# A change to a kernel

A Trainium2 kernel in raw Bass. Each change is traced through the code before it is run; then its result is given, and at the end why.

## The inputs

From the reference program:

~~~python
kernel_name = 'mk_sandwich_d1_jaxref_r4_2120cc'
_drawn_inputs = setup_inputs
def setup_inputs(seed: int=0):
    np.random.seed(seed)
    _w = jnp.asarray
    def _L0_attn_setup():
        import jax, jax.numpy as jnp
        import numpy as np
        DIM = 512
        HIDDEN = 1024
        BATCH = 4
        SEQ = 512
        key = jax.random.key(seed)
        ks = jax.random.split(key, 4)
        scale_in = 1.0 / np.sqrt(DIM)
        scale_out = 1.0 / np.sqrt(HIDDEN)
        return {'x': jax.random.normal(ks[0], (BATCH, SEQ, DIM), dtype=jnp.float32), 'W_in': jax.random.normal(ks[1], (HIDDEN, DIM), dtype=jnp.float32) * scale_in, 'b_in': jnp.zeros((HIDDEN,), dtype=jnp.float32), 'W_out': jax.random.normal(ks[2], (DIM, HIDDEN), dtype=jnp.float32) * scale_out, 'b_out': jnp.zeros((DIM,), dtype=jnp.float32), 'gamma': jnp.ones((HIDDEN,), dtype=jnp.float32), 'beta': jnp.zeros((HIDDEN,), dtype=jnp.float32)}
    _L0_attn_in = _L0_attn_setup()
    def _L0_ffn_setup():
        import jax, jax.numpy as jnp
        import numpy as np
        B, S, H, I = (1, 64, 512, 1536)
        def _quantized_matmul(x, w, scale):
            wq = w.astype(jnp.float8_e4m3fn).astype(x.dtype)
            y = jnp.einsum('bsi,io->bso', x, wq)
            return y * scale
        key = jax.random.key(seed)
        ks = jax.random.split(key, 7)
        return {'x': jax.random.normal(ks[0], (B, S, H), dtype=jnp.float32), 'gate_w': jax.random.normal(ks[1], (H, I), dtype=jnp.float32) * 0.02, 'up_w': jax.random.normal(ks[2], (H, I), dtype=jnp.float32) * 0.02, 'down_w': jax.random.normal(ks[3], (I, H), dtype=jnp.float32) * 0.02, 'gate_scale': jax.random.uniform(ks[4], (I,), dtype=jnp.float32, minval=0.5, maxval=1.5), 'up_scale': jax.random.uniform(ks[5], (I,), dtype=jnp.float32, minval=0.5, maxval=1.5), 'down_scale': jax.random.uniform(ks[6], (H,), dtype=jnp.float32, minval=0.5, maxval=1.5)}
    _L0_ffn_in = _L0_ffn_setup()
    _d = {'L0_attn_x': _L0_attn_in['x'], 'L0_attn_W_in': _L0_attn_in['W_in'], 'L0_attn_b_in': _L0_attn_in['b_in'], 'L0_attn_W_out': _L0_attn_in['W_out'], 'L0_attn_b_out': _L0_attn_in['b_out'], 'L0_attn_gamma': _L0_attn_in['gamma'], 'L0_attn_beta': _L0_attn_in['beta'], 'L0_ffn_gate_w': _L0_ffn_in['gate_w'], 'L0_ffn_up_w': _L0_ffn_in['up_w'], 'L0_ffn_down_w': _L0_ffn_in['down_w'], 'L0_ffn_gate_scale': _L0_ffn_in['gate_scale'], 'L0_ffn_up_scale': _L0_ffn_in['up_scale'], 'L0_ffn_down_scale': _L0_ffn_in['down_scale']}
    _x0 = _d['L0_attn_x']
    _d['L0_attn_x'] = jax.random.normal(jax.random.fold_in(jax.random.key(seed), 1), (2, 1024, 512), dtype=_x0.dtype)
    del _x0
    return _d
def setup_inputs(seed=0):
    import zlib
    import numpy as np
    out = dict(_drawn_inputs(seed))
    spreads = {'L0_attn_b_in': (0.0, 0.1),
     'L0_attn_b_out': (0.0, 0.1),
     'L0_attn_gamma': (1.0, 0.2),
     'L0_attn_beta': (0.0, 0.1)}
    factors = {}
    for name, (base, spread) in spreads.items():
        noise = np.random.default_rng([zlib.crc32(name.encode()), seed]).standard_normal(out[name].shape)
        drawn = base * np.exp(spread * noise) if base else spread * noise
        out[name] = jnp.asarray(drawn.astype(out[name].dtype))
    for name, factor in factors.items():
        out[name] = (out[name] * factor).astype(out[name].dtype)
    return out
~~~

## The kernel

This version passes the check below. Parts that the changes do not touch are left out, as marked.

~~~python
from contextlib import ExitStack
import concourse.bass as bass
from concourse import mybir
P = 128
F32 = mybir.dt.float32
F32R = mybir.dt.float32r
I32 = mybir.dt.int32
ALU = mybir.AluOpType
ACT = mybir.ActivationFunctionType
AX_X = mybir.AxisListType.X
LN_EPS = 1e-5
EXPONENT_BITS = 0x7F800000
LEAST_NORMAL = 2.0 ** -6
ROUNDING_CONSTANT = 1.5 * 2.0 ** 20
E4M3FN_OVERFLOW = 464.0
HUGE = 1e38
class Queue:
    def __init__(self):
        self.items = {"sync": [], "tensor": [], "vector": [], "scalar": [], "gpsimd": []}
        self.added = 0
    def add(self, engine, slot, emit, rank=1):
        self.added += 1
        self.items[engine].append((slot, rank, self.added, emit))
    def emit(self, engine, eng, n):
        for _, _, _, emit in sorted(self.items[engine], key=lambda item: item[:3]):
            emit(eng, n)
def take(eng, sem, count=1):
    eng.wait_ge(sem, count)
    eng.sem_inc(sem, -count)
def pass_on(eng, sem):
    eng.sem_inc(sem, 1)
def recurrent_sandwich_kernel(nc, x, w_in_t, w_out_t, b_in, beta, gamma, b_out, gate_w, up_w, down_w,
                              gate_scale, up_scale, down_scale, identity, out):
    batch, seq, dim = x.shape
    hidden = w_in_t.shape[1]
    inner = gate_w.shape[1]
    KD = dim // P
    KH = hidden // P
    KI = inner // P
    T = 128
    NB = seq // T
    CH = KH * batch
    TOK = batch * T
    SLICES = 4
    TS = T // SLICES
    HALF = dim // 2
# ... lines 47 to 49 left out
    with ExitStack() as ctx:
        def sb(name, shape, dt=F32):
            return ctx.enter_context(nc.sbuf_tensor(name, shape, dt))
        def ps(name, shape):
            return ctx.enter_context(nc.psum_tensor(name, shape, F32))
        def sem(name):
            return ctx.enter_context(nc.semaphore(name))
# ... lines 57 to 60 left out
        down_q = sb("down_q", [P, KI, dim], F32R)
# ... lines 62 to 72 left out
        RAW = 3
# ... lines 74 to 83 left out
        NP = len(pieces)
        peaks = sb("peaks", [P, NP])
        guard = sb("guard", [P, 4])
        x_in = sb("x_in", [P, batch, dim])
        x_norm_t = sb("x_norm_t", [P, KD, TOK])
        u_rows = sb("u_rows", [P, CH, T])
        pairs = sb("pairs", [P, T, CH, 2])
        states = sb("states", [P, CH, T])
        x_res = sb("x_res", [P, batch, dim])
        y = sb("y", [P, batch, dim])
        x1 = sb("x1", [P, batch, dim])
        x1_norm = sb("x1_norm", [P, batch, dim])
        x1_hi = sb("x1_hi", [P, KD, TOK], F32R)
        x1_lo = sb("x1_lo", [P, KD, TOK], F32R)
        NF = 3
# ... lines 99 to 101 left out
        fused_hi = sb("fused_hi", [P, NF, TOK], F32R)
        fused_lo = sb("fused_lo", [P, NF, TOK], F32R)
# ... lines 104 to 109 left out
        wide = [ps(f"wide{i}", [P, 512]) for i in range(4)]
        NG = 3
        gate_up = [ps(f"gate_up{i}", [P, 2, TOK]) for i in range(NG)]
# ... lines 113 to 121 left out
        s_pool_self = sem("s_pool_self")
# ... lines 123 to 139 left out
        s_pairs_u = sem("s_pairs_u")
        s_preact = sem("s_preact")
        s_state = sem("s_state")
# ... lines 143 to 146 left out
        s_wide_free = [sem(f"s_wide_free{i}") for i in range(4)]
        s_gate_up_free = [sem(f"s_gate_up_free{i}") for i in range(NG)]
        s_y_psum = sem("s_y_psum")
        s_x_res = sem("s_x_res")
        s_x_res_free = sem("s_x_res_free")
        s_y_norm = sem("s_y_norm")
        s_x1 = sem("s_x1")
        s_x1_norm = sem("s_x1_norm")
# ... lines 155 to 163 left out
        s_fused_split = sem("s_fused_split")
        s_fused_split_free = sem("s_fused_split_free")
        s_z_psum = sem("s_z_psum")
        s_z_norm = sem("s_z_norm")
        s_out_ready = sem("s_out_ready")
        s_out_stored = sem("s_out_stored")
        def ln_stats(q, slot, w, src, b):
            for half in range(2):
                def halves(eng, n, half=half):
                    eng.bn_stats(stats[w][:, b, half, :], src[:, b, half * HALF:(half + 1) * HALF]).then_inc(
                        s_self[w], 1)
                q.add("vector", slot + half, halves)
            def aggregate(eng, n):
                take(eng, s_self[w], 2)
                eng.bn_aggr(mean_var[w][:, b, :], stats[w][:, b, :, :].rearrange("p h s -> p (h s)")).then_inc(
                    s_mv[w], 1)
            q.add("vector", slot + 2, aggregate)
            def root(eng, n):
                take(eng, s_mv[w])
                eng.tensor_scalar(var_eps[w][:, b:b + 1], mean_var[w][:, b, 1:2], LN_EPS, 1.0, ALU.add,
                                  ALU.mult).then_inc(s_pool_self, 1)
                take(eng, s_pool_self)
                eng.tensor_tensor(rstd[w][:, b:b + 1], var_eps[w][:, b:b + 1], minus_half[:, 0:1],
                                  ALU.pow).then_inc(s_rstd[w], 1)
            q.add("gpsimd", slot + 2, root)
        def ln_apply(eng, w, dst, src, b):
            take(eng, s_rstd[w])
            return eng.tensor_scalar(dst[:, b, :], src[:, b, :], mean_var[w][:, b, 0:1], rstd[w][:, b:b + 1],
                                     ALU.subtract, ALU.mult)
        def setup(q):
            def loads(eng, n):
                eng.dma_start(x_in[:, :, :], x_blocks[0]).then_inc(s_x_in, 16)
                eng.dma_start(ident[:, :], identity).then_inc(s_ident_in, 16)
                eng.dma_start(cols[:, 0, :], b_in).then_inc(s_small_in, 16)
# ... lines 198 to 235 left out
        LAST_POOL_PIECE = max(i for i in range(NP) if by_pool(i))
# ... lines 237 to 240 left out
            def load(eng, n):
                take(eng, s_raw_free[r])
                eng.dma_start(raw[:, r, :], src).then_inc(s_raw_in[r], 16)
# ... lines 244 to 291 left out
        def before(q, at, load_next, first=False):
            for b in range(batch):
                if b == 0:
                    def arrived(eng, n):
                        take(eng, s_x_in, 16)
                    q.add("vector", at["ln1"], arrived)
                ln_stats(q, at["ln1"] + 3 * b, "x", x_in, b)
            for b in range(batch):
                def norm(eng, n, b=b):
                    ln_apply(eng, "x", x_in, x_in, b).then_inc(s_x_norm, 1)
                q.add("vector", at["ln1"] + 10 + 2 * b, norm)
            if load_next is not None:
                def load(eng, n):
                    take(eng, s_x_in_free)
                    if isinstance(n, int):
                        src = x_blocks[load_next(n)]
                    else:
                        src = x_blocks[bass.ds(load_next(n), 1)].rearrange("o t b d -> (o t) b d")
                    eng.dma_start(x_in[:, :, :], src).then_inc(s_x_in, 16)
                q.add("sync", at["t1"] + 5, load)
            for b in range(batch):
                bank = 2 + b
                def transposes(eng, n, b=b, bank=bank):
                    if first and b == 0:
                        take(eng, s_ident_in, 16)
                    take(eng, s_x_norm)
                    take(eng, s_wide_free[bank])
                    for k in range(KD):
                        ins = eng.transpose(wide[bank][:, k * P:(k + 1) * P], x_in[:, b, k * P:(k + 1) * P],
                                            ident[:, :])
                    ins.then_inc(s_t1, 1)
                q.add("tensor", at["t1"] + b, transposes)
                for half in range(2):
                    def copy(eng, n, b=b, bank=bank, half=half):
                        if half == 0:
                            take(eng, s_t1)
                            if b == 0:
                                take(eng, s_x_norm_t_free)
                            if b == batch - 1:
                                pass_on(eng, s_x_in_free)
                        ks = slice(half * KD // 2, (half + 1) * KD // 2)
                        ins = eng.copy(x_norm_t[:, ks, b * P:(b + 1) * P],
                                       wide[bank][:, half * HALF:(half + 1) * HALF].rearrange(
                                           "p (k t) -> p k t", t=P))
                        if half == 1:
                            ins.then_inc(s_x_norm_t, 1)
                    q.add("scalar", at["t1"] + 3 + 2 * b + half, copy)
            for m in range(KH // 2):
                bank = m % 2
                def project(eng, n, m=m, bank=bank):
                    if m == 0:
                        if first:
                            take(eng, s_w_in_in, 16)
                        take(eng, s_x_norm_t, batch)
                        for b in range(batch):
                            pass_on(eng, s_wide_free[2 + b])
                    take(eng, s_wide_free[bank])
                    for jj in range(2):
                        j = 2 * m + jj
                        for k in range(KD):
                            ins = eng.matmul(wide[bank][:, jj * TOK:(jj + 1) * TOK],
                                             w_in_sb[:, k, j * P:(j + 1) * P], x_norm_t[:, k, :],
                                             start=(k == 0), stop=(k == KD - 1))
                    ins.then_inc(s_u_psum, 1)
                q.add("tensor", at["u"] + 7 * m, project)
                for jj in range(2):
                    def add_bias(eng, n, m=m, bank=bank, jj=jj):
                        j = 2 * m + jj
                        if jj == 0:
                            take(eng, s_u_psum)
                            if m == 0:
                                take(eng, s_u_rows_free)
                            if m == KH // 2 - 1:
                                pass_on(eng, s_x_norm_t_free)
                        ins = eng.activation(u_rows[:, j * batch:(j + 1) * batch, :].rearrange("p b t -> p (b t)"),
                                             wide[bank][:, jj * TOK:(jj + 1) * TOK], ACT.Identity,
                                             bias=u_bias[:, j:j + 1])
                        if jj == 1:
                            ins.then_inc(s_wide_free[bank] if m < KH // 2 - 1 else s_u_rows, 1)
                    q.add("scalar", at["u"] + 7 * (m + 1) + jj, add_bias)
            def relay_u(eng, n):
                take(eng, s_u_rows)
                pass_on(eng, s_wide_free[(KH // 2 - 1) % 2])
            q.add("gpsimd", at["pairs"], relay_u)
        def place_u(q, slot, s):
            def place(eng, n):
                ts = slice(s * TS, (s + 1) * TS)
                ins = eng.tensor_scalar(pairs[:, ts, :, 1].rearrange("p t c -> p c t"), u_rows[:, :, ts], 0.0, 1.0,
                                          ALU.add, ALU.mult)
                if s < SLICES - 1:
                    ins.then_inc(s_pairs_u, 1)
                else:
                    ins.then_inc(s_pool_self, 1)
                    take(eng, s_pool_self)
                    pass_on(eng, s_pairs_u)
                    pass_on(eng, s_u_rows_free)
            q.add("gpsimd", slot, place)
        def recurrence(q):
            for t in range(T):
                def pre_activation(eng, n, t=t):
                    if t:
                        eng.wait_ge(s_state, t)
                    if t % TS == 0:
                        if t:
                            pass_on(eng, s_slice_done)
                        take(eng, s_pairs_u)
                    eng.tensor_tensor_scan(preact[:, t % 2, :, :].rearrange("p c k -> p (c k)"),
                                           factors[:, :, :].rearrange("p c k -> p (c k)"),
                                           pairs[:, t, :, :].rearrange("p c k -> p (c k)"), 0.0, ALU.mult,
                                           ALU.add).then_inc(s_preact, 1)
                q.add("vector", t, pre_activation, rank=-2)
                def state(eng, n, t=t):
                    if t % TS == 0:
                        take(eng, s_slice_copied)
                    eng.wait_ge(s_preact, t + 1)
                    eng.activation(pairs[:, (t + 1) % T, :, 0], preact[:, t % 2, :, 1], ACT.Tanh).then_inc(s_state, 1)
                q.add("scalar", t, state, rank=-1)
            def end_vector(eng, n):
                take(eng, s_state, T)
                pass_on(eng, s_slice_done)
            q.add("vector", T, end_vector, rank=2)
            q.add("scalar", T, lambda eng, n: eng.sem_inc(s_preact, -T), rank=2)
        def copy_states(q, slot, s):
            def collect(eng, n):
                take(eng, s_slice_done)
                if s == 0:
                    take(eng, s_states_free)
                first, last = s * TS + 1, (s + 1) * TS + 1
                end = min(last, T)
                ins = eng.tensor_scalar(states[:, :, first - 1:end - 1],
                                        pairs[:, first:end, :, 0].rearrange("p t c -> p c t"), 0.0, 1.0, ALU.add,
                                        ALU.mult)
                if last > T:
                    ins = eng.tensor_scalar(states[:, :, T - 1:T],
                                            pairs[:, 0:1, :, 0].rearrange("p t c -> p c t"), 0.0, 1.0, ALU.add,
                                            ALU.mult)
                    ins.then_inc(s_pool_self, 1)
                    take(eng, s_pool_self)
                    pass_on(eng, s_states)
                    pass_on(eng, s_slice_copied)
                else:
                    ins.then_inc(s_slice_copied, 1)
            q.add("gpsimd", slot, collect)
        def after(q, at, first=False):
            def load_residual(eng, n):
                take(eng, s_x_res_free)
                if isinstance(n, int):
                    src = x_blocks[n - 1]
                else:
                    src = x_blocks[bass.ds(n - 1, 1)].rearrange("o t b d -> (o t) b d")
                eng.dma_start(x_res[:, :, :], src).then_inc(s_x_res, 16)
            q.add("sync", 0, load_residual)
            for b in range(batch):
                start = at["y"] + 15 * b
                def project(eng, n, b=b):
                    if b == 0:
                        if first:
                            take(eng, s_w_out_in, 16)
                        take(eng, s_states)
                    take(eng, s_wide_free[b])
                    for j in range(KH):
                        ins = eng.matmul(wide[b][:, :], states[:, j * batch + b, :], w_out_sb[:, j, :],
                                         start=(j == 0), stop=(j == KH - 1))
                    ins.then_inc(s_y_psum, 1)
                q.add("tensor", start, project)
                for half in range(2):
                    def add_bias(eng, n, b=b, half=half):
                        hs = slice(half * HALF, (half + 1) * HALF)
                        if half == 0:
                            take(eng, s_y_psum)
                            if b == batch - 1:
                                pass_on(eng, s_states_free)
                        eng.tensor_tensor(y[:, b, hs], wide[b][:, hs], b_out_rows[:, hs],
                                          ALU.add).then_inc(s_self["y"], 1)
                    q.add("vector", start + 16 + half, add_bias)
                def free_bank(eng, n, b=b):
                    take(eng, s_self["y"], 2)
                    pass_on(eng, s_wide_free[b])
                q.add("vector", start + 18, free_bank)
                ln_stats(q, start + 18, "y", y, b)
                def norm(eng, n, b=b):
                    ln_apply(eng, "y", y, y, b).then_inc(s_y_norm, 1)
                q.add("vector", start + 24, norm)
                def residual(eng, n, b=b):
                    take(eng, s_y_norm)
                    if b == 0:
                        take(eng, s_x_res, 16)
                    eng.tensor_tensor(x1[:, b, :], y[:, b, :], x_res[:, b, :], ALU.add).then_inc(s_x1, 1)
                q.add("gpsimd", start + 24, residual)
                def arrived(eng, n, b=b):
                    take(eng, s_x1)
                    if b == batch - 1:
                        pass_on(eng, s_x_res_free)
                q.add("vector", start + 28, arrived)
                ln_stats(q, start + 28, "r", x1, b)
                def norm2(eng, n, b=b):
                    take(eng, s_x1_norm_free)
                    ln_apply(eng, "r", x1_norm, x1, b).then_inc(s_x1_norm, 1)
                q.add("vector", start + 34, norm2)
                bank = 2 + b
                t2 = at["t2"][b]
                def transposes(eng, n, b=b, bank=bank):
                    take(eng, s_x1_norm)
                    take(eng, s_wide_free[bank])
                    for k in range(KD):
                        ins = eng.transpose(wide[bank][:, k * P:(k + 1) * P], x1_norm[:, b, k * P:(k + 1) * P],
                                            ident[:, :])
                    ins.then_inc(s_t2, 1)
                q.add("tensor", t2, transposes)
                for half in range(2):
                    ks = slice(half * KD // 2, (half + 1) * KD // 2)
                    def high(eng, n, b=b, bank=bank, half=half, ks=ks):
                        if half == 0:
                            take(eng, s_t2)
# ... lines 506 to 508 left out
                        eng.copy(x1_hi[:, ks, b * P:(b + 1) * P],
                                 wide[bank][:, half * HALF:(half + 1) * HALF].rearrange("p (k t) -> p k t", t=P)
                                 ).then_inc(s_x1_hi, 1)
                    q.add("scalar", t2 + 2 + half, high)
                for half in range(2):
                    ks = slice(half * KD // 2, (half + 1) * KD // 2)
                    def low(eng, n, b=b, bank=bank, half=half, ks=ks):
                        if half == 0:
                            take(eng, s_x1_hi, 2)
# ... lines 518 to 520 left out
                            x1_hi[:, ks, b * P:(b + 1) * P].bitcast(F32), ALU.subtract)
                        if half == 1:
                            ins.then_inc(s_x1_split, 1)
                    q.add("vector", t2 + 4 + half, low)
            def gate_up_chunk(i):
                g = i % NG
                slot = at["ffn"] + int(i * at["chunk"])
                def products(eng, n):
                    if i == 0:
                        take(eng, s_x1_split, batch)
                        for b in range(batch):
                            pass_on(eng, s_wide_free[2 + b])
                        if first:
                            take(eng, s_quantised)
                    take(eng, s_gate_up_free[g])
                    for v, w_q in enumerate((gate_q, up_q)):
                        for k in range(KD):
                            for part in (x1_hi, x1_lo):
                                ins = eng.matmul(gate_up[g][:, v, :], w_q[:, k, i * P:(i + 1) * P], part[:, k, :],
                                                 start=(k == 0 and part is x1_hi),
                                                 stop=(k == KD - 1 and part is x1_lo))
                    ins.then_inc(s_gate_up, 1)
                q.add("tensor", slot, products)
                f = i % NF
                def sigmoid(eng, n):
                    if first and i == 0:
                        take(eng, s_guarded)
                    take(eng, s_gate_up)
                    if i == KI - 1:
                        pass_on(eng, s_x1_split_free)
                    eng.activation(sigm[:, f, :], gate_up[g][:, 0, :], ACT.Sigmoid,
                                   scale=gate_scale_sb[:, i:i + 1]).then_inc(s_sigm, 1)
                q.add("scalar", slot + 5, sigmoid)
                def silu(eng, n):
                    take(eng, s_sigm)
                    eng.scalar_tensor_tensor(out=gated[:, f, :], in0=gate_up[g][:, 0, :],
                                             scalar=gate_scale_sb[:, i:i + 1], in1=sigm[:, f, :], op0=ALU.mult,
                                             op1=ALU.mult).then_inc(s_self["fused"], 1)
                q.add("vector", slot + 6, silu)
                def times_up(eng, n):
                    take(eng, s_self["fused"])
                    take(eng, s_fused_free)
                    eng.scalar_tensor_tensor(out=fused[:, f, :], in0=gate_up[g][:, 1, :],
                                             scalar=up_scale_sb[:, i:i + 1], in1=gated[:, f, :], op0=ALU.mult,
                                             op1=ALU.mult).then_inc(s_fused, 1)
                q.add("vector", slot + 7, times_up)
                def split(eng, n):
                    take(eng, s_fused)
                    pass_on(eng, s_gate_up_free[g])
                    take(eng, s_fused_split_free)
                    eng.tensor_scalar(fused_hi[:, f, :], fused[:, f, :], 0.0, 1.0, ALU.add,
                                      ALU.mult).then_inc(s_pool_self, 1)
                    take(eng, s_pool_self)
                    eng.tensor_tensor(fused_lo[:, f, :], fused[:, f, :], fused_hi[:, f, :].bitcast(F32),
                                      ALU.subtract).then_inc(s_pool_self, 1)
                    take(eng, s_pool_self)
                    pass_on(eng, s_fused_free)
                    pass_on(eng, s_fused_split)
                q.add("gpsimd", slot + 7, split)
            def down_chunk(i, slot):
                f = i % NF
                def products(eng, n):
                    take(eng, s_fused_split)
                    for b in range(batch):
                        if i == 0:
                            take(eng, s_wide_free[2 + b])
                        for part in (fused_hi, fused_lo):
                            ins = eng.matmul(wide[2 + b][:, :], part[:, f, b * P:(b + 1) * P], down_q[:, i, :],
                                             start=(i == 0 and part is fused_hi),
                                             stop=(i == KI - 1 and part is fused_lo))
                        if i == KI - 1:
                            ins.then_inc(s_z_psum, 1)
                    if i < KI - 1:
                        ins.then_inc(s_fused_split_free, 1)
                q.add("tensor", slot, products)
            LAG = 2
            for i in range(KI):
                gate_up_chunk(i)
                if i >= LAG:
                    down_chunk(i - LAG, at["ffn"] + int(i * at["chunk"]) + 2)
            for i in range(KI - LAG, KI):
                down_chunk(i, at["ffn"] + int((KI - 1) * at["chunk"]) + 8)
        def tail(q, start):
            for b in range(batch):
                at_b = start + 6 * b
                for half in range(2):
                    def rescale(eng, n, b=b, half=half):
                        hs = slice(half * HALF, (half + 1) * HALF)
                        if half == 0 and b == 0:
                            take(eng, s_out_stored, 16)
                        if half == 0:
                            take(eng, s_z_psum)
                            if b == batch - 1:
                                pass_on(eng, s_fused_split_free)
                        eng.tensor_tensor(z[:, b, hs], wide[2 + b][:, hs], down_scale_rows[:, hs],
                                          ALU.mult).then_inc(s_self["z"], 1)
                    q.add("vector", at_b + half, rescale)
                def free_bank(eng, n, b=b):
                    take(eng, s_self["z"], 2)
                    pass_on(eng, s_wide_free[2 + b])
                q.add("vector", at_b + 2, free_bank)
                ln_stats(q, at_b + 2, "z", z, b)
                def norm(eng, n, b=b):
                    ln_apply(eng, "z", z, z, b).then_inc(s_z_norm, 1)
                q.add("vector", at_b + 9, norm)
                def residual(eng, n, b=b):
                    take(eng, s_z_norm)
                    ins = eng.tensor_tensor(z[:, b, :], z[:, b, :], x1[:, b, :], ALU.add)
                    if b == batch - 1:
                        ins.then_inc(s_out_ready, 1)
                q.add("gpsimd", at_b + 9, residual)
            def store(eng, n):
                take(eng, s_out_ready)
                if isinstance(n, int):
                    dst = out_blocks[n - 2]
                else:
                    dst = out_blocks[bass.ds(n - 2, 1)].rearrange("o t b d -> (o t) b d")
                eng.dma_start(dst, z[:, :, :]).then_inc(s_out_stored, 16)
            q.add("sync", start + 16, store)
        AT_BEFORE = {"ln1": 14, "t1": 30, "u": 33, "pairs": 62}
        AT_AFTER = {"y": 0, "t2": (47, 61), "ffn": 63, "chunk": 5.2}
        START_BEFORE = {"ln1": 0, "t1": 20, "u": 22, "pairs": 60}
        def period(n, scan, next_block, last_block, finished, load_next=None, pieces_at=None):
            q = Queue()
            if last_block:
                copy_states(q, 0, SLICES - 1)
            if scan:
                place_u(q, 0, SLICES - 1)
                recurrence(q)
                for s in range(SLICES - 1):
                    copy_states(q, (s + 1) * TS, s)
            if finished:
                tail(q, 1)
            if next_block:
                before(q, AT_BEFORE, load_next)
                for s in range(SLICES - 1):
                    place_u(q, max(AT_BEFORE["pairs"], (s + 1) * TS), s)
            if last_block:
                after(q, AT_AFTER, first=(n == 1))
            if pieces_at:
# ... lines 661 to 668 left out
        EARLY = 10
# ... lines 670 to 686 left out
        def run(name, eng):
            for q, n, turns in periods:
                if turns == 1:
                    q.emit(name, eng, n)
                else:
                    with eng.Fori(n, n + turns) as turn:
                        q.emit(name, eng, turn)
        block = ctx.enter_context(nc.Block())
        @block.sync
        def _(eng):
            for s in s_raw_free + [s_x_res_free]:
                eng.sem_inc(s, 1)
            run("sync", eng)
            take(eng, s_out_stored, 16)
        @block.tensor
        def _(eng):
            for s in s_wide_free + s_gate_up_free:
                eng.sem_inc(s, 1)
            run("tensor", eng)
        @block.vector
        def _(eng):
            for s, count in ((s_x1_norm_free, batch), (s_fused_free, NF), (s_out_stored, 16)):
                eng.sem_inc(s, count)
            run("vector", eng)
        @block.scalar
        def _(eng):
            for s, count in ((s_x_norm_t_free, 1), (s_u_rows_free, 1), (s_x1_split_free, 1),
                             (s_slice_copied, SLICES)):
                eng.sem_inc(s, count)
            run("scalar", eng)
        @block.gpsimd
        def _(eng):
            for s, count in ((s_states_free, 1), (s_fused_split_free, NF)):
                eng.sem_inc(s, count)
            run("gpsimd", eng)
def kernel(**inputs):
# ... lines 723 to 747 left out
    args = [nc.dram_tensor(name, v.shape, _mybir.dt.from_np(v.dtype), kind="ExternalInput").ap()
            for name, v in arrays.items()]
    shape = a["L0_attn_x"].shape
    args.append(nc.dram_tensor("out", shape, _mybir.dt.float32, kind="ExternalOutput").ap())
# ... lines 752 to 755 left out
~~~

## The check

Each version is built for the chip and then run in the instruction-level simulator with its race detector on. The run must end, and the outputs must be finite and agree with the reference within bounds. A version can fail by a data race, a semaphore race, a deadlock, NaN or inf, wrong values, a read of memory that it has not written, or a refusal by the build. The simulator fills memory that was never written with NaN and refuses most reads of bytes that still belong to an earlier tile.

## Change 1, to the kernel above

~~~diff
--- before.py
+++ after.py
@@ -24,9 +24,16 @@
     def emit(self, engine, eng, n):
         for _, _, _, emit in sorted(self.items[engine], key=lambda item: item[:3]):
             emit(eng, n)
+        take_out(eng)
+TAKEN = {}
 def take(eng, sem, count=1):
-    eng.wait_ge(sem, count)
-    eng.sem_inc(sem, -count)
+    seen = TAKEN.get(sem.name, (0, sem))[0] + count
+    TAKEN[sem.name] = (seen, sem)
+    eng.wait_ge(sem, seen)
+def take_out(eng):
+    for seen, sem in TAKEN.values():
+        eng.sem_inc(sem, -seen)
+    TAKEN.clear()
 def pass_on(eng, sem):
     eng.sem_inc(sem, 1)
 def recurrent_sandwich_kernel(nc, x, w_in_t, w_out_t, b_in, beta, gamma, b_out, gate_w, up_w, down_w,
@@ -167,17 +174,18 @@
         s_z_norm = sem("s_z_norm")
         s_out_ready = sem("s_out_ready")
         s_out_stored = sem("s_out_stored")
-        def ln_stats(q, slot, w, src, b):
+        s_last_stored = sem("s_last_stored")
+        def ln_stats(q, halves_at, whole_at, w, src, b):
             for half in range(2):
                 def halves(eng, n, half=half):
                     eng.bn_stats(stats[w][:, b, half, :], src[:, b, half * HALF:(half + 1) * HALF]).then_inc(
                         s_self[w], 1)
-                q.add("vector", slot + half, halves)
+                q.add("vector", halves_at[half], halves)
             def aggregate(eng, n):
                 take(eng, s_self[w], 2)
                 eng.bn_aggr(mean_var[w][:, b, :], stats[w][:, b, :, :].rearrange("p h s -> p (h s)")).then_inc(
                     s_mv[w], 1)
-            q.add("vector", slot + 2, aggregate)
+            q.add("vector", whole_at, aggregate)
             def root(eng, n):
                 take(eng, s_mv[w])
                 eng.tensor_scalar(var_eps[w][:, b:b + 1], mean_var[w][:, b, 1:2], LN_EPS, 1.0, ALU.add,
@@ -185,7 +193,7 @@
                 take(eng, s_pool_self)
                 eng.tensor_tensor(rstd[w][:, b:b + 1], var_eps[w][:, b:b + 1], minus_half[:, 0:1],
                                   ALU.pow).then_inc(s_rstd[w], 1)
-            q.add("gpsimd", slot + 2, root)
+            q.add("gpsimd", whole_at, root)
         def ln_apply(eng, w, dst, src, b):
             take(eng, s_rstd[w])
             return eng.tensor_scalar(dst[:, b, :], src[:, b, :], mean_var[w][:, b, 0:1], rstd[w][:, b:b + 1],
@@ -294,12 +302,12 @@
                 if b == 0:
                     def arrived(eng, n):
                         take(eng, s_x_in, 16)
-                    q.add("vector", at["ln1"], arrived)
-                ln_stats(q, at["ln1"] + 3 * b, "x", x_in, b)
+                    q.add("vector", at["x_halves"][0][0], arrived)
+                ln_stats(q, at["x_halves"][b], at["x_whole"][b], "x", x_in, b)
             for b in range(batch):
                 def norm(eng, n, b=b):
                     ln_apply(eng, "x", x_in, x_in, b).then_inc(s_x_norm, 1)
-                q.add("vector", at["ln1"] + 10 + 2 * b, norm)
+                q.add("vector", at["x_norm"][b], norm)
             if load_next is not None:
                 def load(eng, n):
                     take(eng, s_x_in_free)
@@ -308,19 +316,19 @@
                     else:
                         src = x_blocks[bass.ds(load_next(n), 1)].rearrange("o t b d -> (o t) b d")
                     eng.dma_start(x_in[:, :, :], src).then_inc(s_x_in, 16)
-                q.add("sync", at["t1"] + 5, load)
+                q.add("sync", at["t1_copy"][-1], load)
             for b in range(batch):
-                bank = 2 + b
+                bank = gate_up[b][:, :, :].rearrange("p v t -> p (v t)")
                 def transposes(eng, n, b=b, bank=bank):
                     if first and b == 0:
                         take(eng, s_ident_in, 16)
                     take(eng, s_x_norm)
-                    take(eng, s_wide_free[bank])
+                    take(eng, s_gate_up_free[b])
                     for k in range(KD):
-                        ins = eng.transpose(wide[bank][:, k * P:(k + 1) * P], x_in[:, b, k * P:(k + 1) * P],
+                        ins = eng.transpose(bank[:, k * P:(k + 1) * P], x_in[:, b, k * P:(k + 1) * P],
                                             ident[:, :])
                     ins.then_inc(s_t1, 1)
-                q.add("tensor", at["t1"] + b, transposes)
+                q.add("tensor", at["t1"], transposes)
                 for half in range(2):
                     def copy(eng, n, b=b, bank=bank, half=half):
                         if half == 0:
@@ -331,11 +339,10 @@
                                 pass_on(eng, s_x_in_free)
                         ks = slice(half * KD // 2, (half + 1) * KD // 2)
                         ins = eng.copy(x_norm_t[:, ks, b * P:(b + 1) * P],
-                                       wide[bank][:, half * HALF:(half + 1) * HALF].rearrange(
-                                           "p (k t) -> p k t", t=P))
+                                       bank[:, half * HALF:(half + 1) * HALF].rearrange("p (k t) -> p k t", t=P))
                         if half == 1:
                             ins.then_inc(s_x_norm_t, 1)
-                    q.add("scalar", at["t1"] + 3 + 2 * b + half, copy)
+                    q.add("scalar", at["t1_copy"][2 * b + half], copy)
             for m in range(KH // 2):
                 bank = m % 2
                 def project(eng, n, m=m, bank=bank):
@@ -344,7 +351,7 @@
                             take(eng, s_w_in_in, 16)
                         take(eng, s_x_norm_t, batch)
                         for b in range(batch):
-                            pass_on(eng, s_wide_free[2 + b])
+                            pass_on(eng, s_gate_up_free[b])
                     take(eng, s_wide_free[bank])
                     for jj in range(2):
                         j = 2 * m + jj
@@ -353,7 +360,7 @@
                                              w_in_sb[:, k, j * P:(j + 1) * P], x_norm_t[:, k, :],
                                              start=(k == 0), stop=(k == KD - 1))
                     ins.then_inc(s_u_psum, 1)
-                q.add("tensor", at["u"] + 7 * m, project)
+                q.add("tensor", at["u"][m], project)
                 for jj in range(2):
                     def add_bias(eng, n, m=m, bank=bank, jj=jj):
                         j = 2 * m + jj
@@ -368,7 +375,7 @@
                                              bias=u_bias[:, j:j + 1])
                         if jj == 1:
                             ins.then_inc(s_wide_free[bank] if m < KH // 2 - 1 else s_u_rows, 1)
-                    q.add("scalar", at["u"] + 7 * (m + 1) + jj, add_bias)
+                    q.add("scalar", at["u_copy"][m] + jj, add_bias)
             def relay_u(eng, n):
                 take(eng, s_u_rows)
                 pass_on(eng, s_wide_free[(KH // 2 - 1) % 2])
@@ -390,7 +397,7 @@
             for t in range(T):
                 def pre_activation(eng, n, t=t):
                     if t:
-                        eng.wait_ge(s_state, t)
+                        take(eng, s_state)
                     if t % TS == 0:
                         if t:
                             pass_on(eng, s_slice_done)
@@ -403,14 +410,13 @@
                 def state(eng, n, t=t):
                     if t % TS == 0:
                         take(eng, s_slice_copied)
-                    eng.wait_ge(s_preact, t + 1)
+                    take(eng, s_preact)
                     eng.activation(pairs[:, (t + 1) % T, :, 0], preact[:, t % 2, :, 1], ACT.Tanh).then_inc(s_state, 1)
                 q.add("scalar", t, state, rank=-1)
             def end_vector(eng, n):
-                take(eng, s_state, T)
+                take(eng, s_state)
                 pass_on(eng, s_slice_done)
             q.add("vector", T, end_vector, rank=2)
-            q.add("scalar", T, lambda eng, n: eng.sem_inc(s_preact, -T), rank=2)
         def copy_states(q, slot, s):
             def collect(eng, n):
                 take(eng, s_slice_done)
@@ -432,6 +438,24 @@
                 else:
                     ins.then_inc(s_slice_copied, 1)
             q.add("gpsimd", slot, collect)
+        LAG = 2
+        LATE = 3
+        def down_chunk(q, i, slot):
+            f = i % NF
+            def products(eng, n):
+                take(eng, s_fused_split)
+                for b in range(batch):
+                    if i == 0:
+                        take(eng, s_wide_free[2 + b])
+                    for part in (fused_hi, fused_lo):
+                        ins = eng.matmul(wide[2 + b][:, :], part[:, f, b * P:(b + 1) * P], down_q[:, i, :],
+                                         start=(i == 0 and part is fused_hi),
+                                         stop=(i == KI - 1 and part is fused_lo))
+                    if i == KI - 1:
+                        ins.then_inc(s_z_psum, 1)
+                if i < KI - 1:
+                    ins.then_inc(s_fused_split_free, 1)
+            q.add("tensor", slot, products)
         def after(q, at, first=False):
             def load_residual(eng, n):
                 take(eng, s_x_res_free)
@@ -442,7 +466,6 @@
                 eng.dma_start(x_res[:, :, :], src).then_inc(s_x_res, 16)
             q.add("sync", 0, load_residual)
             for b in range(batch):
-                start = at["y"] + 15 * b
                 def project(eng, n, b=b):
                     if b == 0:
                         if first:
@@ -453,7 +476,7 @@
                         ins = eng.matmul(wide[b][:, :], states[:, j * batch + b, :], w_out_sb[:, j, :],
                                          start=(j == 0), stop=(j == KH - 1))
                     ins.then_inc(s_y_psum, 1)
-                q.add("tensor", start, project)
+                q.add("tensor", at["y"][b], project)
                 for half in range(2):
                     def add_bias(eng, n, b=b, half=half):
                         hs = slice(half * HALF, (half + 1) * HALF)
@@ -463,31 +486,31 @@
                                 pass_on(eng, s_states_free)
                         eng.tensor_tensor(y[:, b, hs], wide[b][:, hs], b_out_rows[:, hs],
                                           ALU.add).then_inc(s_self["y"], 1)
-                    q.add("vector", start + 16 + half, add_bias)
+                    q.add("vector", at["y_copy"][b] + half, add_bias)
                 def free_bank(eng, n, b=b):
                     take(eng, s_self["y"], 2)
                     pass_on(eng, s_wide_free[b])
-                q.add("vector", start + 18, free_bank)
-                ln_stats(q, start + 18, "y", y, b)
+                q.add("vector", at["y_copy"][b] + 2, free_bank)
+                c = at["y_copy"][b]
+                ln_stats(q, (c + 2, c + 3), c + 4, "y", y, b)
                 def norm(eng, n, b=b):
                     ln_apply(eng, "y", y, y, b).then_inc(s_y_norm, 1)
-                q.add("vector", start + 24, norm)
+                q.add("vector", at["y_norm"][b], norm)
                 def residual(eng, n, b=b):
                     take(eng, s_y_norm)
                     if b == 0:
                         take(eng, s_x_res, 16)
-                    eng.tensor_tensor(x1[:, b, :], y[:, b, :], x_res[:, b, :], ALU.add).then_inc(s_x1, 1)
-                q.add("gpsimd", start + 24, residual)
+                    eng.tensor_tensor(x_res[:, b, :], y[:, b, :], x_res[:, b, :], ALU.add).then_inc(s_x1, 1)
+                q.add("gpsimd", at["y_norm"][b], residual)
                 def arrived(eng, n, b=b):
                     take(eng, s_x1)
-                    if b == batch - 1:
-                        pass_on(eng, s_x_res_free)
-                q.add("vector", start + 28, arrived)
-                ln_stats(q, start + 28, "r", x1, b)
+                c = at["r"][b]
+                q.add("vector", c, arrived)
+                ln_stats(q, (c, c + 1), c + 2, "r", x_res, b)
                 def norm2(eng, n, b=b):
                     take(eng, s_x1_norm_free)
-                    ln_apply(eng, "r", x1_norm, x1, b).then_inc(s_x1_norm, 1)
-                q.add("vector", start + 34, norm2)
+                    ln_apply(eng, "r", x1_norm, x_res, b).then_inc(s_x1_norm, 1)
+                q.add("vector", at["r_norm"][b], norm2)
                 bank = 2 + b
                 t2 = at["t2"][b]
                 def transposes(eng, n, b=b, bank=bank):
@@ -509,7 +532,7 @@
                         eng.copy(x1_hi[:, ks, b * P:(b + 1) * P],
                                  wide[bank][:, half * HALF:(half + 1) * HALF].rearrange("p (k t) -> p k t", t=P)
                                  ).then_inc(s_x1_hi, 1)
-                    q.add("scalar", t2 + 2 + half, high)
+                    q.add("scalar", at["t2_high"][b] + half, high)
                 for half in range(2):
                     ks = slice(half * KD // 2, (half + 1) * KD // 2)
                     def low(eng, n, b=b, bank=bank, half=half, ks=ks):
@@ -521,10 +544,17 @@
                             x1_hi[:, ks, b * P:(b + 1) * P].bitcast(F32), ALU.subtract)
                         if half == 1:
                             ins.then_inc(s_x1_split, 1)
-                    q.add("vector", t2 + 4 + half, low)
+                    q.add("vector", at["t2_high"][b] + 2 + half, low)
+            def keep(eng, n):
+                eng.tensor_scalar(x1[:, :, :].rearrange("p b d -> p (b d)"),
+                                  x_res[:, :, :].rearrange("p b d -> p (b d)"), 0.0, 1.0, ALU.add,
+                                  ALU.mult).then_inc(s_pool_self, 1)
+                take(eng, s_pool_self)
+                pass_on(eng, s_x_res_free)
+            q.add("gpsimd", at["keep"], keep)
             def gate_up_chunk(i):
                 g = i % NG
-                slot = at["ffn"] + int(i * at["chunk"])
+                slot = at["ffn"] + 3.65 * i + 1.82 * min(max(0, i - LAG), KI - LAG - LATE)
                 def products(eng, n):
                     if i == 0:
                         take(eng, s_x1_split, batch)
@@ -550,20 +580,20 @@
                         pass_on(eng, s_x1_split_free)
                     eng.activation(sigm[:, f, :], gate_up[g][:, 0, :], ACT.Sigmoid,
                                    scale=gate_scale_sb[:, i:i + 1]).then_inc(s_sigm, 1)
-                q.add("scalar", slot + 5, sigmoid)
+                q.add("scalar", int(slot + 4.5), sigmoid)
                 def silu(eng, n):
                     take(eng, s_sigm)
                     eng.scalar_tensor_tensor(out=gated[:, f, :], in0=gate_up[g][:, 0, :],
                                              scalar=gate_scale_sb[:, i:i + 1], in1=sigm[:, f, :], op0=ALU.mult,
                                              op1=ALU.mult).then_inc(s_self["fused"], 1)
-                q.add("vector", slot + 6, silu)
+                q.add("vector", int(slot + 6), silu)
                 def times_up(eng, n):
                     take(eng, s_self["fused"])
                     take(eng, s_fused_free)
                     eng.scalar_tensor_tensor(out=fused[:, f, :], in0=gate_up[g][:, 1, :],
                                              scalar=up_scale_sb[:, i:i + 1], in1=gated[:, f, :], op0=ALU.mult,
                                              op1=ALU.mult).then_inc(s_fused, 1)
-                q.add("vector", slot + 7, times_up)
+                q.add("vector", int(slot + 7), times_up)
                 def split(eng, n):
                     take(eng, s_fused)
                     pass_on(eng, s_gate_up_free[g])
@@ -576,33 +606,17 @@
                     take(eng, s_pool_self)
                     pass_on(eng, s_fused_free)
                     pass_on(eng, s_fused_split)
-                q.add("gpsimd", slot + 7, split)
-            def down_chunk(i, slot):
-                f = i % NF
-                def products(eng, n):
-                    take(eng, s_fused_split)
-                    for b in range(batch):
-                        if i == 0:
-                            take(eng, s_wide_free[2 + b])
-                        for part in (fused_hi, fused_lo):
-                            ins = eng.matmul(wide[2 + b][:, :], part[:, f, b * P:(b + 1) * P], down_q[:, i, :],
-                                             start=(i == 0 and part is fused_hi),
-                                             stop=(i == KI - 1 and part is fused_lo))
-                        if i == KI - 1:
-                            ins.then_inc(s_z_psum, 1)
-                    if i < KI - 1:
-                        ins.then_inc(s_fused_split_free, 1)
-                q.add("tensor", slot, products)
-            LAG = 2
+                q.add("gpsimd", int(slot + 7), split)
+                return slot
             for i in range(KI):
-                gate_up_chunk(i)
-                if i >= LAG:
-                    down_chunk(i - LAG, at["ffn"] + int(i * at["chunk"]) + 2)
-            for i in range(KI - LAG, KI):
-                down_chunk(i, at["ffn"] + int((KI - 1) * at["chunk"]) + 8)
-        def tail(q, start):
+                slot = gate_up_chunk(i)
+                if LAG <= i < KI + LAG - LATE:
+                    down_chunk(q, i - LAG, slot + 3.6)
+        def tail(q, at, last=False):
+            for i in range(KI - LATE, KI):
+                down_chunk(q, i, at["down"])
             for b in range(batch):
-                at_b = start + 6 * b
+                c = at["z_copy"][b]
                 for half in range(2):
                     def rescale(eng, n, b=b, half=half):
                         hs = slice(half * HALF, (half + 1) * HALF)
@@ -614,32 +628,37 @@
                                 pass_on(eng, s_fused_split_free)
                         eng.tensor_tensor(z[:, b, hs], wide[2 + b][:, hs], down_scale_rows[:, hs],
                                           ALU.mult).then_inc(s_self["z"], 1)
-                    q.add("vector", at_b + half, rescale)
+                    q.add("vector", c + half, rescale)
                 def free_bank(eng, n, b=b):
                     take(eng, s_self["z"], 2)
                     pass_on(eng, s_wide_free[2 + b])
-                q.add("vector", at_b + 2, free_bank)
-                ln_stats(q, at_b + 2, "z", z, b)
+                q.add("vector", c + 2, free_bank)
+                ln_stats(q, at["z_halves"][b], at["z_whole"][b], "z", z, b)
                 def norm(eng, n, b=b):
                     ln_apply(eng, "z", z, z, b).then_inc(s_z_norm, 1)
-                q.add("vector", at_b + 9, norm)
+                q.add("vector", at["z_norm"][b], norm)
                 def residual(eng, n, b=b):
                     take(eng, s_z_norm)
                     ins = eng.tensor_tensor(z[:, b, :], z[:, b, :], x1[:, b, :], ALU.add)
                     if b == batch - 1:
                         ins.then_inc(s_out_ready, 1)
-                q.add("gpsimd", at_b + 9, residual)
+                q.add("gpsimd", at["z_norm"][b], residual)
             def store(eng, n):
                 take(eng, s_out_ready)
                 if isinstance(n, int):
                     dst = out_blocks[n - 2]
                 else:
                     dst = out_blocks[bass.ds(n - 2, 1)].rearrange("o t b d -> (o t) b d")
-                eng.dma_start(dst, z[:, :, :]).then_inc(s_out_stored, 16)
-            q.add("sync", start + 16, store)
-        AT_BEFORE = {"ln1": 14, "t1": 30, "u": 33, "pairs": 62}
-        AT_AFTER = {"y": 0, "t2": (47, 61), "ffn": 63, "chunk": 5.2}
-        START_BEFORE = {"ln1": 0, "t1": 20, "u": 22, "pairs": 60}
+                eng.dma_start(dst, z[:, :, :]).then_inc(s_last_stored if last else s_out_stored, 16)
+            q.add("sync", at["z_norm"][-1] + 1, store)
+        AT_BEFORE = {"x_halves": ((0, 1), (2, 3)), "x_whole": (4, 4), "x_norm": (11, 12), "t1": 14,
+                     "t1_copy": (20, 21, 22, 23), "u": (38, 45, 52, 61), "u_copy": (45, 53, 61, 69), "pairs": 71}
+        AT_AFTER = {"y": (0, 16), "y_copy": (17, 38), "y_norm": (24, 45), "r": (28, 49), "r_norm": (34, 55),
+                    "t2": (51, 60), "t2_high": (54, 63), "ffn": 68, "keep": 80}
+        AT_TAIL = {"down": 15, "z_copy": (24, 26), "z_halves": ((30, 31), (32, 33)), "z_whole": (35, 35),
+                   "z_norm": (41, 42)}
+        START_BEFORE = {"x_halves": ((0, 1), (2, 3)), "x_whole": (4, 4), "x_norm": (11, 12), "t1": 20,
+                        "t1_copy": (22, 23, 24, 25), "u": (26, 34, 42, 50), "u_copy": (34, 42, 50, 58), "pairs": 60}
         def period(n, scan, next_block, last_block, finished, load_next=None, pieces_at=None):
             q = Queue()
             if last_block:
@@ -648,9 +667,9 @@
                 place_u(q, 0, SLICES - 1)
                 recurrence(q)
                 for s in range(SLICES - 1):
-                    copy_states(q, (s + 1) * TS, s)
+                    copy_states(q, (40, 66, 97)[s], s)
             if finished:
-                tail(q, 1)
+                tail(q, AT_TAIL, last=(n == NB + 1))
             if next_block:
                 before(q, AT_BEFORE, load_next)
                 for s in range(SLICES - 1):
@@ -697,7 +716,7 @@
             for s in s_raw_free + [s_x_res_free]:
                 eng.sem_inc(s, 1)
             run("sync", eng)
-            take(eng, s_out_stored, 16)
+            eng.wait_ge(s_last_stored, 16)
         @block.tensor
         def _(eng):
             for s in s_wide_free + s_gate_up_free:
~~~

### Trace

1. The diff in order.
- `take` now waits for a running total, kept per semaphore name in `TAKEN`; `take_out` subtracts the totals at the end of each `emit`.
- New `s_last_stored`; `ln_stats` takes separate slots for its halves and its aggregate.
- `before`: new slot tables; the t1 transposes move from `wide[2 + b]` to `gate_up[b]`, under `s_gate_up_free[b]`.
- `recurrence`: `s_state` and `s_preact` go through `take`; the scalar `-T` item goes.
- `down_chunk` is lifted out, with `LATE = 3`; three down chunks go into `tail`.
- `after`: the residual is made in place in `x_res`; `keep` copies it to `x1` and passes `s_x_res_free`.
- FFN slots become fractional on the tensor queue.
- `tail`: new slots; the last store signals `s_last_stored`.
- `copy_states` moves from `(s + 1) * TS` to `(40, 66, 97)[s]`; `"pairs"` goes from 62 to 71.

2. `take`. Constants: seq 1024, T 128, NB 8, batch 2, KI 12, TOK 256. Take `s_wide_free[0]` on tensor: it starts at 1, and the first take waits for 1. After a release it stands at 2, and the second take waits for 2. `take_out` subtracts the sum, so the residue equals the old one. Each printed semaphore has one taking engine; `s_out_stored`, formerly taken by vector and sync, is now taken by vector only, with `eng.wait_ge(s_last_stored, 16)` on sync. In a `Fori` body, `emit` is called once and `TAKEN.clear()` ends it, so a turn is self-contained.

3. `s_state` and `s_preact`. Vector t = 1 waits for 1, t = 127 for 127, and `end_vector` for 128; scalar state t waits for t + 1. These are the old values. Vector subtracts 128 from `s_state` before its next scan at t = 0, and scalar cannot raise `s_state` again until that scan. An early `s_preact` increment just adds to the value; scalar subtracts before its own next wait. Equal to the old protocol.

4. `ln_stats` with both blocks' halves issued ahead. For z: rescale b=0 gives 2, `free_bank` waits 2 (slot 26, added before rescale b=1 at 26); rescale b=1 gives 4, waited as 4. Halves at 30 to 33 bring 8; the aggregates wait for 6 and 8. All increments come from the vector queue, which the Trainium skill's ScalarE/VectorE queue note calls strict FIFO, so 6 means the b=0 halves.

5. t1 in `gate_up[b]`. [P, 2, 256] fp32 is 2048 bytes, one bank, and viewed as 512 columns holds four 128-column transposes. Is the bank still being read by the previous period's FFN? The transposes take `s_gate_up_free[b]`, which `split` raises after `s_fused`, hence after silu and times_up. The u project returns it after `take(eng, s_x_norm_t, batch)`, when the scalar copies are complete. That line closes it.

6. Late down chunks. `LAG <= i < KI + LAG - LATE` is 2 to 10, so down 0 to 8 run in the period and 9, 10, 11 in the next `tail` at slot 15. `split` 11 needs twelve frees: 3 + 9 = 12, enough. The three unconsumed `s_fused_split` counts carry over. Does something write `wide[2]` or `wide[3]` between down 8 and down 9? t1 has left, y and u use banks 0 and 1, and t2 is at slots 51 and 60, behind `s_wide_free[2 + b]` raised by the tail's `free_bank`. The accumulation group stays whole.

7. `s_fused_split_free` has two sources. Could `split` 2 see 3 from down 9, down 10 and down 0 without the rescale's count? Down 0 follows t2 on tensor, and t2 of b=1 waits for `s_wide_free[3]`, raised after that rescale's `pass_on`. So the third count is the rescale's.

8. `x_res` in place. `keep` (gpsimd 80) hands `x_res` back to the load. Has vector finished `norm2` (34, 55)? `split` 0 at gpsimd slot 75 takes `s_fused` from vector's `times_up` at 75, behind `norm2` in that FIFO. The old `x1` reader, the tail's residual at 41 and 42, is earlier on gpsimd, and `split` 0's own `take(eng, s_pool_self)` at 75, on gpsimd compute issued after that residual, covers it before `keep` writes `x1`. Ordered.

9. `copy_states` against `place_u`. Place slots are `max(AT_BEFORE["pairs"], (s + 1) * TS)`: 71, 71, 96. Copy slots are now 40, 66, 97. For s = 0, copy 40 precedes place 71; for s = 1, 66 precedes 71. For s = 2, place is at 96 and copy at 97. Before, both were at 96, and `copy_states`, added first, won the tie.

Why the order matters: `place` writes `pairs[:, 64:96, :, 1]` for the next block. The scans at t = 64 to 95 read `pairs[:, t, :, :]`, both columns, on vector. `place` for s = 2 has no wait of its own. Its protection was the `take(eng, s_slice_done)` in `collect` s = 2, raised by vector at t = 96 after `take(eng, s_state)` has reached 96.

10. Does another gpsimd wait before slot 96 give the same order? By then `collect` has taken the slice 3 signal of the last block (slot 0) and those of t = 32 and t = 64. FFN slots: chunk 4 is 68 + 14.6 + 3.64 = 86.24, its `split` at `int(93.24)` = 93; chunk 5 is 68 + 18.25 + 5.46 = 91.71, its `split` at 98. So the last wait on vector before place 96 is `s_fused` of chunk 4, raised by vector's `times_up` at slot 93. That covers scans through t = 93 only. Scans t = 94 and t = 95 are issued after it, and each needs a Tanh on scalar first. `relay_u` at 71 waits on scalar's slot 70, earlier still. `s_fused_split_free` at chunk 4 depends on an early down chunk, not on a later scan. So the write to columns 94 and 95 has nothing to order it against those reads.

In a period with `scan` and `next_block` but no `last_block`, the printed order is weaker: `relay_u` covers scans up to about t = 70, leaving 71 to 95 open. The first periods' extra gpsimd work is in omitted lines; the steady period needs none of it for the finding.

11. Could the overlap be harmless because column 0 and column 1 are apart? The Tanh writes column 0, but `pairs[:, t, :, :].rearrange("p c k -> p (c k)")` in the scan reads column 1 too: the bytes that `place` writes. They do overlap.

12. Weighing. The cumulative semaphores, the bank moves, the late down chunks and the in-place residual all hold. The swapped 96/97 order removes the wait that let gpsimd refill slice 2 of `pairs`. The forecast is a data race between gpsimd's `place` for s = 2 and vector's scans at the end of that slice. Wrong values could follow on some timings, but the unordered access would be met first.

Verdict before the run: it fails with a data race (chance of passing: 4 in 100).

### Result

The version failed with a data race.

~~~text
RaceCondition: Single-core race (core 0)
WRITE(pairs) without proper synchronization with prior op READ(pairs) which is DVE instruction #231, but this WRITE is only synchronized with DVE instructions through #230.
Prior Instruction I-2507 : DVE TensorScalarPtr wait:S[s_state]>=95 out=[dt.float32@preact_set+32:[[64, 128], [1, 32]]] in=[dt.float32@factors_set:[[32, 128], [1, 32]], 0, dt.float32@pairs_set+3040:[[4096, 128], [1, 32]]] op0=AluOpType.mult reverse0=False op1=AluOpType.add reverse1=False apply_transpose=False is_tensor_scalar_addr=False is_scalar_tensor_tensor=True is_tensor_tensor_scan=True negate_second_output=False  update:S[s_preact]++1
Current Instruction I-6250 :  PL TensorScalarPtr out=[dt.float32@pairs_set+2049:[[4096, 128], [2, 16], [32, 32]]] in=[dt.float32@u_rows_set+64:[[2048, 128], [128, 16], [1, 32]], 0, 1] op0=AluOpType.add reverse0=False op1=AluOpType.mult reverse1=False apply_transpose=False is_tensor_scalar_addr=False is_scalar_tensor_tensor=False is_tensor_tensor_scan=False negate_second_output=False  update:S[s_pairs_u]++1
~~~

## Trying a fix

Step 9 found it. DVE #231 waits for `s_state` >= 95 and reads from 3040 = 95 * 32: scan t = 95. The `PL` write at 2049 = 64 * 32 + 1 is `place` for s = 2. `collect` for s = 2 must precede it; slot 96 restores that through the tie.

~~~diff
--- before.py
+++ after.py
@@ -668,5 +668,5 @@
                 recurrence(q)
                 for s in range(SLICES - 1):
-                    copy_states(q, (40, 66, 97)[s], s)
+                    copy_states(q, (40, 66, 96)[s], s)
             if finished:
                 tail(q, AT_TAIL, last=(n == NB + 1))
~~~

At slot 96 `copy_states` is added first, so gpsimd takes `s_slice_done`, raised after `s_state` reached 96, before `place` for s = 2 writes columns 64 to 95. Slots 40 and 66 already precede 71. No count changes, and vector raises the signal at t = 96 before its `take(eng, s_pairs_u)`, whose count came at slot 0, so no cycle appears. The remaining risk is a second fault among the moved slots or cumulative waits, hidden by this one. Chance of passing: 88 in 100.

The patched version passed the check.

The pass confirms that putting the slice 2 copy back ahead of its placement closes the race. This cures the fault through a real wait and adds no order beyond the original. It gives up only the move of the third copy from 96 to 97. Giving the s = 2 `place_u` a slot after 97 instead would keep that move. The patched version was not run on a chip.

## Why change 1 failed

Where another engine may still be reading the bytes, a write that has no wait of its own depends on an earlier item of its queue that carries one. `Queue.emit` sorts by slot, rank and order of adding, so a tie once kept `collect` ahead of `place`; the change broke it.

A chip would be exposed too: the Trainium skill's architecture page says engines synchronise only through semaphores, and unsynced access to the same memory is a real hazard. With unlucky timing the scan takes the next block's u; not run.

The trace in hindsight. The forecast was right, and step 9 decided it.

Step 10 is wider than the report: "leaving 71 to 95 open" holds for printed lines, but the message shows order through #230, so scan 94 was covered. The printed vector items before a t = 95 scan in the n = 1 period total about 280, so #231 likely lies in the first scanning period. There left-out gpsimd work probably added the order. Step 10's steady-period finding, scans 94 and 95, follows from its slots but was not run.

The patched version's pass supports steps 2 to 8 in the simulator only.

To carry over. When queue slots are retimed, list for each read or write of shared bytes without its own wait the earlier item on that engine whose wait protects it, and check that the new slots, ties included, keep that item first.
